# A change to a kernel

A Trainium2 kernel in raw Bass. Each change is traced through the code before it is run; then its result is given, and at the end why.

## The inputs

From the reference program:

~~~python
kernel_name = 'mk_xattn_ffn_d1_seqx_r4_0f6130'
~~~

The reference program's inputs, by name, type and shape:

~~~text
x: float32 [64, 128, 256]
ctx_768: float32 [64, 128, 192]
mask_BxS2_bk0: bool [64, 128]
L0_xattn_ln_x_g: float32 [192]
L0_xattn_ln_x_b: float32 [192]
L0_xattn_ln_l_g: float32 [256]
L0_xattn_ln_l_b: float32 [256]
L0_xattn_qn_g: float32 [64]
L0_xattn_kn_g: float32 [64]
L0_xattn_Wq: float32 [256, 256]
L0_xattn_Wkv: float32 [512, 192]
L0_xattn_Wlkv: float32 [512, 256]
L0_xattn_Wo: float32 [256, 256]
L0_xattn_bo: float32 [256]
L0_ffn_router_weight: float32 [32, 256]
L0_ffn_router_bias: float32 [32]
L0_ffn_gate_w: float32 [32, 128, 256]
L0_ffn_up_w: float32 [32, 128, 256]
L0_ffn_down_w: float32 [32, 256, 128]
L0_ffn_shared_gate_w: float32 [256, 256]
L0_ffn_shared_up_w: float32 [256, 256]
L0_ffn_shared_down_w: float32 [256, 256]
~~~

## The kernel

This version passes the check below. Parts that the changes do not touch are left out, as marked.

~~~python
import concourse.bass as bass
from concourse import mybir
from contextlib import ExitStack
P = 128
NB, D, DC = 64, 256, 192
H, DH = 4, 64
E, I, TOPK, NG = 32, 128, 4, 4
UNITS = NB // 2
T = NB * P
ROW = D + 2
TILES = (T * TOPK + E * (P - 1)) // P
SLOTS = 8
TILES = -(-TILES // SLOTS) * SLOTS
FILL = 4
NPT = -(-TILES // P)
KC = DC - P
LN_EPS, RMS_EPS = 1e-5, 1e-8
SCALE, ROUTE_SCALE = DH ** -0.5, 2.5
NEG = 1e30
BIG = 3e38
NOWHERE = T * TOPK + 7
class Unit:
    def __init__(self, i, par):
        self.i, self.par = i, par
        self.n = 2 * i + par
    def __add__(self, d):
        q, r = divmod(self.par + d, 2)
        return Unit(self.i + q, r)
    def exists(self):
        return not isinstance(self.n, int) or 0 <= self.n < UNITS
def ge(eng, sem, value):
    if isinstance(value, int) and value <= 0:
        return
    eng.wait_ge(sem, value)
def upto(value, cap):
    return min(value, cap) if isinstance(value, int) else value
def at(start, n):
    return slice(start, start + n) if isinstance(start, int) else bass.ds(start, n)
def steps_of_phase_a(eng, step, peeled=4):
    for s in range(4):
        step(Unit(s // 2, s % 2))
    with eng.Fori(2, (UNITS + 2 - peeled) // 2) as i:
        step(Unit(i, 0))
        step(Unit(i, 1))
    for s in range(UNITS + 2 - peeled, UNITS + 2):
        step(Unit(s // 2, s % 2))
def steps_of_phase_c(eng, step):
    for s in range(2):
        step(Unit(0, s))
    with eng.Fori(1, UNITS // 2 - 1) as i:
        step(Unit(i, 0))
        step(Unit(i, 1))
    for s in range(UNITS - 2, UNITS + 1):
        step(Unit(s // 2, s % 2))
RSQRT_STEPS = 8
N_LINKS = 4 + RSQRT_STEPS
G_LINKS, C_LINKS, R_LINKS = 8, 13, 23
H_LINKS = 2
K_LINKS = 1 + RSQRT_STEPS
BLANK_UNIT = 16 * 2 * TOPK // FILL
CONSTS = 20
MADE = 17
def build(nc, x, ctx, mask, ln_x_g, ln_x_b, ln_l_g, ln_l_b, qn_g, kn_g, wq, wkv, wlkv, wo, bo,
          rw, rb, gate, up, down, sgate, sup, sdown, out):
    fp32, bf16, i32, u8 = mybir.dt.float32, mybir.dt.bfloat16, mybir.dt.int32, mybir.dt.uint8
    ALU, ACT, AX = mybir.AluOpType, mybir.ActivationFunctionType, mybir.AxisListType.X
    lists = nc.dram_tensor("lists", [TILES * P, ROW], fp32).ap()
    expert_out = nc.dram_tensor("expert_out", [T * TOPK, D], fp32).ap()
    tile_table = nc.dram_tensor("tile_table", [NPT * P], i32).ap()
    with ExitStack() as c:
        def sb(name, shape, dt=fp32):
            return c.enter_context(nc.sbuf_tensor(name, shape, dt))
        def pb(name, shape):
            return c.enter_context(nc.psum_tensor(name, shape, fp32))
        def sem(name):
            return c.enter_context(nc.semaphore(name))
# ... lines 77 to 103 left out
        sq = part(2, 3 * D)
# ... lines 105 to 111 left out
        oT = part(D)
        vv = part(4 * 2, H, DH + 1)
        late = 2 * E + 2 * 2 * P + 2 * TOPK * E + 2 * TOPK * ROW
        assert used[0] <= E * 3 * D - late
        used[0] = E * 3 * D - late
        w_r = part(2, E)
# ... lines 118 to 127 left out
        ones_sq = sb("ones_sq", [P, P], bf16)
        tri = sb("tri", [P, P], bf16)
        gl, bl = sb("gl", [P, 2]), sb("bl", [P, 2])
        gx, bx = sb("gx", [P, 2]), sb("bx", [P, 2])
        gqk = sb("gqk", [P, 3])
        bo_b = sb("bo_b", [P, D])
        rb_b = sb("rb_b", [P, 1, E])
        stats = sb("stats", [P, 6, 6])
        mv = sb("mv", [P, 6, 2])
        va, ra, nb = sb("va", [P, 6]), sb("ra", [P, 6]), sb("nb", [P, 6])
        ss, rq = sb("ss", [P, 24]), sb("rq", [P, 24])
        ry, rt = sb("ry", [P, 6]), sb("rt", [P, 6])
        half, ky = sb("half", [P, 12]), sb("ky", [P, 2, 12])
        nmax = sb("nmax", [P, 2, H])
        rden = sb("rden", [P, H])
        esc = sb("esc", [P, 2, E])
        sc = sb("sc", [P, 2, E])
        sfc = sb("sfc", [P, 2, E])
        g8 = sb("g8", [P, 2, NG, 8])
        gs = sb("gs", [P, 2, 10])
        gr = sb("gr", [P, 2, 10])
        m8 = sb("m8", [P, 2, 8])
# ... lines 150 to 156 left out
        before = sb("before", [P, 2, E], bf16)
# ... lines 158 to 186 left out
        consts = sem("consts")
        made = sem("made")
        shared_in = sem("shared_in")
        gains = sem("gains")
        loaded = [sem("loaded0"), sem("loaded1")]
        mask_ready = sem("mask_ready")
        hats, xhat = sem("hats"), sem("xhat")
        t_x, t_c, t_k, t_q, t_n = sem("t_x"), sem("t_c"), sem("t_k"), sem("t_q"), sem("t_n")
        e_x, e_c, e_k, e_q, e_n = sem("e_x"), sem("e_c"), sem("e_k"), sem("e_q"), sem("e_n")
        pa_full, pb_full, pc_full = sem("pa_full"), sem("pb_full"), sem("pc_full")
        pa_free, pb_free, pc_free = sem("pa_free"), sem("pb_free"), sem("pc_free")
        sq_full, ss_done, scaled = sem("sq_full"), sem("ss_done"), [sem("scaled0"), sem("scaled1")]
        s_full, m_done, exp_done = sem("s_full"), sem("m_done"), sem("exp_done")
        pt_full, pt_ev = sem("pt_full"), sem("pt_ev")
        pv_full, on_done, ot_full, ot_ev = sem("pv_full"), sem("on_done"), sem("ot_full"), sem("ot_ev")
        y_full, y_done = sem("y_full"), sem("y_done")
        pay_x, lg_full, lg_exp = sem("pay_x"), sem("lg_full"), sem("lg_exp")
        ch_done, pos_full = sem("ch_done"), sem("pos_full")
        before_done = sem("before_done")
        rows_ready = sem("rows_ready")
        scat = [sem("scat0"), sem("scat1")]
        dI, dK, dN, dR, dS = sem("dI"), sem("dK"), sem("dN"), sem("dR"), sem("dS")
        q3, qH, weighed = sem("q3"), sem("qH"), sem("weighed")
        placed = sem("placed")
        biased = sem("biased")
        ranks_read = sem("ranks_read")
        table_made = sem("table_made")
        table_out, table_in = sem("table_out"), sem("table_in")
        dB = sem("dB")
        blank = [sem("blank0"), sem("blank1")]
        blank_start = sem("blank_start")
        weights_e = sem("weights_e")
# ... lines 219 to 239 left out
        block = c.enter_context(nc.Block())
        def apart(eng, sem, value):
            if isinstance(value, int):
                return ge(eng, sem, value)
            value = eng.to_reg(value)
            eng.wait_ge(made, MADE)
            eng.wait_ge(sem, value)
        def scaling(j):
            return (nqk[:, j, :].rearrange("p (g d) -> p g d", d=DH), raw[:, j, :].rearrange("p (g d) -> p g d", d=DH),
                    rq[:, 12 * j:12 * j + 12].rearrange("p (g o) -> p g o", o=1).to_broadcast([P, 12, DH]))
        def paid(u):
            return pay_last if isinstance(u.n, int) and u.n == UNITS - 1 else pay[:, 2 * u.par:2 * u.par + 2]
        def slots(u):
            return slot[:, 2 if paid(u) is pay_last else u.par]
        def arrived(t, n):
            return 16 * (t // SLOTS + 1) if isinstance(t, int) else 16 // SLOTS * (t - n) + 16
        def left(t, n):
            return 16 * (t // SLOTS) if isinstance(t, int) else 16 // SLOTS * (t - n)
        def rsqrt(link, y, v, g, t):
            link(nc.vector.tensor_scalar(g.bitcast(i32), v.bitcast(i32), -0.5, float(0x5f3759df), ALU.mult, ALU.add))
            link(nc.vector.tensor_tensor(t, g, g, ALU.mult))
            link(nc.vector.tensor_tensor(t, t, v, ALU.mult))
            link(nc.vector.scalar_tensor_tensor(t, t, -10.0 / 3.0, t, ALU.add, ALU.mult))
            link(nc.vector.scalar_tensor_tensor(g, t, 5.0, g, ALU.add, ALU.mult))
            link(nc.vector.scalar_tensor_tensor(t, g, -27.0 / 1024.0, g, ALU.mult, ALU.mult))
            link(nc.vector.tensor_tensor(t, t, v, ALU.mult))
            link(nc.vector.scalar_tensor_tensor(y, t, 9.0 / 16.0, g, ALU.add, ALU.mult))
        def col(v, a, b):
            return v[a:b].rearrange("(p o) -> p o", o=1)
        def wide(v):
            return v.rearrange("(a n) -> a n", a=1).to_broadcast([P, v.shape[0]])
        er = arena[:, 0:2 * 2 * TOPK * D].rearrange("p (a j k n) -> p a j k n", a=2, j=2, k=TOPK)
        used[0] = 2 * 2 * TOPK * D
# ... lines 273 to 278 left out
        def _(sp):
            def load(u):
                apart(sp, hats, u.n - 1)
                apart(sp, mask_ready, u.n - 1)
                sp.dma_start(x1[:, at(2 * u.n, 2), :],
# ... lines 284 to 307 left out
            def blank_pages(at_page, n, signal):
                for m in range(0, n, FILL):
                    sp.dma_start(lists[at((at_page + m) * P, FILL * P), :].rearrange("(k p) n -> p k n", p=P),
                                 pad[:, :, :]).then_inc(signal, 16)
            def blank_unit(u):
                apart(sp, blank[u.par], BLANK_UNIT * u.i)
                blank_pages(2 * TOPK * u.n + E, 2 * TOPK, blank[u.par])
            def step(s):
                if (s + 3).exists():
                    load(s + 3)
                if s.exists():
                    blank_unit(s)
            sp.wait_ge(made, MADE)
            load(Unit(1, 0))
            blank_pages(0, E, blank_start)
# ... lines 323 to 339 left out
            def load_tile(t, n):
                if not (isinstance(t, int) and t < SLOTS):
                    apart(sp, xst_full, t - SLOTS + 1)
                    apart(sp, dest_kept, t - SLOTS + 1)
                sp.dma_start(xs[n], lists[at(t * P, P), :]).then_inc(xs_in[n], 16)
            for n in range(SLOTS):
# ... lines 346 to 353 left out
            def load_er(u):
                apart(sp, dC, u.n - 1)
                sp.dma_start(er[:, u.par], er_d[:, at(2 * u.n, 2)]).then_inc(er_in[u.par], 16)
            load_er(Unit(0, 0))
# ... lines 358 to 361 left out
                load_er(Unit(i, 0))
                load_er(Unit(i, 1))
        @block.gpsimd
        def _(pool):
            pool.memset(ident[:, :], 0.0).then_inc(q3, 1)
            pool.memset(tri[:, :], 0.0).then_inc(q3, 1)
            pool.memset(ones_sq[:, :], 1.0).then_inc(made, 1)
            pool.memset(ones_row[:, :], 1.0).then_inc(made, 1)
            pool.memset(ones_e[:, :], 1.0).then_inc(made, 1)
            pool.memset(half[:, :], -0.5).then_inc(made, 1)
            pool.memset(mask_row[:, :, :, :, :], 0.0).then_inc(q3, 1)
            pool.memset(vv[:, :, :, :], 1.0).then_inc(made, 1)
            pool.memset(before[:, :, :], 0.0).then_inc(made, 1)
            pool.memset(gs[:, :, :], BIG).then_inc(made, 1)
            pool.memset(t36[:, :, :], BIG).then_inc(made, 1)
            pool.memset(pad[:, :, 0:D + 1], 0.0).then_inc(made, 1)
            pool.memset(pad[:, :, D + 1:ROW].bitcast(i32), NOWHERE).then_inc(made, 1)
            pool.memset(kept[:, :, :], 0.0).then_inc(made, 1)
            pool.memset(off[:, :, :], 0.0).then_inc(made, 1)
            pool.memset(given[:, :, :], 0.0).then_inc(made, 1)
            pool.iota(first[:, :], pattern=[[P * P, NPT]], base=0, channel_multiplier=P,
                      allow_small_or_imprecise_dtypes=True).then_inc(made, 1)
            pool.iota(place[:, :, :], pattern=[[P * TOPK, 2], [1, TOPK]], base=0,
                      channel_multiplier=TOPK).then_inc(made, 1)
            pool.wait_ge(q3, 3)
            pool.affine_select(out=ident[:, :], in_=ident[:, :], compare_op=ALU.not_equal, fill=1.0,
                               base=0, pattern=[[-1, P]], channel_multiplier=1).then_inc(made, 1)
            pool.affine_select(out=tri[:, :], in_=tri[:, :], compare_op=ALU.is_ge, fill=1.0,
                               base=0, pattern=[[-1, P]], channel_multiplier=1).then_inc(made, 1)
            pool.wait_ge(made, MADE)
            def mask_bias(u):
                apart(pool, loaded[u.par], 48 * (u.i + 1))
                apart(pool, s_full, 2 * (u.n - 1))
                pool.tensor_scalar(mask_row[0:1, u.par, :, 0, 0:P], mask_u8[0:1, u.par], NEG, -NEG,
                                   ALU.mult, ALU.add)
                pool.tensor_scalar(mask_row[0:1, u.par, :, 1, 0:P], mask_u8[0:1, u.par], NEG, -NEG,
                                   ALU.mult, ALU.add).then_inc(mask_ready, 1)
            def head_norms(u):
                v, y = ss[:, 0:12], rq[:, 0:12]
                n = [0]
                def link(ins):
                    n[0] += 1
                    ins.then_inc(qH, 1)
                    apart(pool, qH, H_LINKS * u.n + n[0])
                apart(pool, ss_done, 2 * u.n + 1)
                link(pool.tensor_scalar(v, v, 1.0 / DH, RMS_EPS * RMS_EPS, ALU.mult, ALU.max))
                link(pool.tensor_tensor(y, v, half[:, :], ALU.pow))
                assert n[0] == H_LINKS
            def scale_first(u):
                head_norms(u)
                apart(pool, pb_free, 2 * u.n + 1)
                apart(pool, t_q, u.n)
                pool.tensor_tensor(*scaling(0), ALU.mult).then_inc(scaled[0], 1)
            def add_bias(u):
                apart(pool, hats, u.n + 1)
                xu = x1[:, at(2 * u.n, 2), :]
                pool.tensor_tensor(xu, xu, bo_b[:, :].rearrange("p (o n) -> p o n", o=1).to_broadcast([P, 2, D]),
                                   ALU.add).then_inc(biased, 1)
            def places(u):
                apart(pool, pay_x, 2 * u.n + 2)
                apart(pool, placed, 2 * u.n)
                pool.tensor_copy(paid(u)[:, :, :, D + 1:ROW].bitcast(i32),
                                 place[:, :, :].rearrange("p j (k o) -> p j k o", o=1)).then_inc(placed, 1)
                apart(pool, placed, 2 * u.n + 1)
                pool.tensor_scalar(place[:, :, :], place[:, :, :], float(2 * P * TOPK), None, ALU.add)\
                    .then_inc(placed, 1)
            def weights(u):
                apart(pool, dR, R_LINKS * (u.n + 1))
                pool.tensor_tensor(paid(u)[:, :, :, D:D + 1],
                                   w4[:, :, :].rearrange("p j (k o) -> p j k o", o=1),
                                   wsum[:, :].rearrange("p (j k o) -> p j k o", k=1, o=1).to_broadcast([P, 2, TOPK, 1]),
                                   ALU.mult).then_inc(weighed, 1)
            def scatter(u):
                apart(pool, weighed, u.n + 1)
                apart(pool, rows_ready, u.n + 1)
                if isinstance(u.n, int) and u.n == 0:
                    pool.wait_ge(blank_start, 16 * E // FILL)
                apart(pool, blank[u.par], BLANK_UNIT * (u.i + 1))
                for j in range(2):
                    for k in range(TOPK):
                        pool.indirect_dma_start(
                            lists, bass.IndirectOffsetOnAxis(ap=slots(u)[:, j, k:k + 1], axis=0),
                            paid(u)[:, j, k, :], None).then_inc(scat[u.par], 16)
            def step(s):
                if (s + 1).exists():
                    scale_first(s + 1)
                if (s + 2).exists():
                    add_bias(s + 2)
                if (s + -2).exists():
                    places(s + -2)
                if (s + 2).exists():
                    mask_bias(s + 2)
                if (s + -2).exists():
                    weights(s + -2)
                    scatter(s + -2)
            mask_bias(Unit(0, 0))
            mask_bias(Unit(0, 1))
            scale_first(Unit(0, 0))
            add_bias(Unit(0, 0))
            add_bias(Unit(0, 1))
            steps_of_phase_a(pool, step)
            def keep_dest(t, n):
                apart(pool, xs_in[n], arrived(t, n))
                apart(pool, y_out[n], left(t, n))
                pool.tensor_copy(dest[:, n, :], xs[n][:, D:ROW].bitcast(i32)).then_inc(dest_kept, 1)
            def scatter_tile(t, n):
                apart(pool, dest_kept, t + 1)
                apart(pool, yy_done, t + 1)
                pool.indirect_dma_start(
                    expert_out, bass.IndirectOffsetOnAxis(ap=dest[:, n, 1:2], axis=0),
                    yy[n], None, bounds_check=T * TOPK - 1, oob_is_err=False).then_inc(y_out[n], 16)
            for t in range(SLOTS):
                keep_dest(t, t)
# ... lines 475 to 483 left out
        def _(pe):
            pe.wait_ge(consts, 16 * CONSTS)
            pe.wait_ge(made, MADE)
            def turn_inputs(u):
                pe.wait_ge(xhat, u.n + 1)
# ... lines 489 to 541 left out
            def turn_k(u, j):
                bank = ps[1 - j]
                pe.wait_ge(scaled[j], u.n + 1)
                if j == 0:
                    pe.wait_ge(e_c, u.n + 1)
# ... lines 547 to 553 left out
            def turn_q(u):
                pe.wait_ge(e_k, 2 * u.n + 1)
                for k in range(2):
                    for j in range(2):
                        m = pe.transpose(ps[1][:, k * D + j * P:k * D + (j + 1) * P],
                                         nqk[:, j, k * P:(k + 1) * P], ident[:, :])
                m.then_inc(t_q, 1)
            def scores(u, j):
                b = 2 * u.n + j
# ... lines 563 to 600 left out
            def out_proj(u, j):
                b = 2 * u.n + j
                pe.wait_ge(ot_ev, b + 1)
                pe.wait_ge(pb_free, upto(2 * u.n + 4, NB))
                for k in range(2):
                    m = pe.matmul(ps[2 + j][:, 0:D], oT[:, k * P:(k + 1) * P], w_o[:, k, :], start=k == 0, stop=k == 1)
# ... lines 607 to 629 left out
            def step(s):
                a, cc, r = s + 1, s + -1, s + -2
                if s.exists():
                    scores(s, 0)
                if a.exists():
                    project_q(a, 0)
                    project_kv(a, 0)
                    project_v(a, 0)
                if s.exists():
                    turn_probs(s, 0)
                if a.exists():
                    project_q(a, 1)
                if s.exists():
                    scores(s, 1)
                if a.exists():
                    project_kv(a, 1)
                if s.exists():
                    mix_values(s, 0)
                    turn_probs(s, 1)
                    turn_o(s, 0)
                if a.exists():
                    project_v(a, 1)
                if a.exists():
                    turn_k(a, 0)
                if s.exists():
                    mix_values(s, 1)
                if r.exists():
                    positions(r)
                if cc.exists():
                    turn_n1(cc)
                if s.exists():
                    out_proj(s, 0)
                    turn_o(s, 1)
                if a.exists():
                    turn_k(a, 1)
                if cc.exists():
                    logits(cc)
                if a.exists():
                    turn_q(a)
                if s.exists():
                    out_proj(s, 1)
                if (s + 2).exists():
                    turn_inputs(s + 2)
# ... lines 673 to 707 left out
            def expert(t):
                return pe.value_load(tab[0:1, at(t, 1)], min_val=0, max_val=E - 1)
# ... lines 710 to 756 left out
            def step(s):
                if s.exists():
                    shared_up(s, 0)
                if (s + -1).exists():
                    shared_down(s + -1)
                if (s + 1).exists():
                    shared_turn(s + 1)
                if s.exists():
                    shared_up(s, 1)
# ... lines 766 to 768 left out
        def _(act):
            act.wait_ge(made, MADE)
            def normalise(u):
                act.wait_ge(dN, N_LINKS * (u.n + 1))
                ge(act, t_x, u.n)
                for j in range(2):
                    a = act.activation(x_hat[:, j, :], x1[:, at(2 * u.n + j, 1), :].rearrange("p a n -> p (a n)"),
                                       ACT.Identity, bias=nb[:, j:j + 1], scale=ra[:, j:j + 1])
                a.then_inc(xhat, 1)
                ge(act, t_c, u.n)
                for j in range(2):
                    a = act.activation(c_hat[:, j, :], c_in[:, u.par, j, :],
                                       ACT.Identity, bias=nb[:, 2 + j:3 + j], scale=ra[:, 2 + j:3 + j])
                a.then_inc(hats, 1)
            def rows_to_scatter(u, j):
                if j == 0:
                    act.wait_ge(dN, N_LINKS * (u.n + 4))
                    if paid(u) is not pay_last:
                        ge(act, scat[u.par], 128 * u.i)
                act.activation(paid(u)[:, j, :, 0:D], x1[:, at(2 * u.n + j, 1), :].to_broadcast([P, TOPK, D]),
                               ACT.Identity, bias=nb[:, 4 + j:5 + j], scale=ra[:, 4 + j:5 + j]).then_inc(pay_x, 1)
            def inputs(u):
                act.wait_ge(t_x, u.n + 1)
                ge(act, pc_full, 2 * u.n)
                for k in range(2):
                    a = act.activation(lnT[:, k, :], ps[0][:, k * D:(k + 1) * D], ACT.Identity,
                                       bias=bl[:, k:k + 1], scale=gl[:, k:k + 1])
                a.then_inc(e_x, 1)
                act.wait_ge(t_c, u.n + 1)
                act.activation(cT[:, 0, :], ps[1][:, 0:D], ACT.Identity, bias=bx[:, 0:1], scale=gx[:, 0:1])
                act.activation(cT[0:KC, 1, :], ps[1][0:KC, D:2 * D], ACT.Identity,
                               bias=bx[0:KC, 1:2], scale=gx[0:KC, 1:2]).then_inc(e_c, 1)
            def projected_q(u, j):
                b = 2 * u.n + j
                act.wait_ge(pa_full, b + 1)
                ge(act, ss_done, b - 1)
                act.activation(sq[:, j, 0:2 * D], ps[2][:, :], ACT.Square)
                ge(act, scaled[j], u.n)
                act.activation(raw[:, j, 0:2 * D], ps[2][:, :], ACT.Copy).then_inc(pa_free, 1)
            def projected_kv(u, j):
                b = 2 * u.n + j
                act.wait_ge(pb_full, b + 1)
                act.activation(sq[:, j, 2 * D:3 * D], ps[3][:, 0:D], ACT.Square).then_inc(sq_full, 1)
                act.activation(raw[:, j, 2 * D:3 * D], ps[3][:, 0:D], ACT.Copy)
                ge(act, pv_full, 2 * u.n - 3 + j)
                act.activation(vv[:, 4 * u.par + 2 * j, :, 0:DH],
                               ps[3][:, D:2 * D].rearrange("p (h d) -> p h d", d=DH), ACT.Copy).then_inc(pb_free, 1)
            def values_copy(u, j):
                b = 2 * u.n + j
                act.wait_ge(pc_full, b + 1)
                act.activation(vv[:, 4 * u.par + 2 * j + 1, :, 0:DH],
                               ps[4][:, 0:D].rearrange("p (h d) -> p h d", d=DH), ACT.Copy).then_inc(pc_free, 1)
            def exps(u, j):
                b = 2 * u.n + j
                act.wait_ge(m_done, b + 1)
                ge(act, pt_full, b - 1)
                for g in range(H):
                    a = act.activation(probs[:, j, g, :], psS[:, g // 2, g % 2], ACT.Exp,
                                       bias=nmax[:, j, g:g + 1])
                a.then_inc(exp_done, 1)
            def probs_copy(u, j):
                b = 2 * u.n + j
                act.wait_ge(pt_full, b + 1)
                ge(act, pv_full, b - 1)
                for key in range(2):
                    a = act.activation(probsT[:, j, key, :], psS[:, key].rearrange("p a n -> p (a n)"), ACT.Copy)
                a.then_inc(pt_ev, 1)
            def o_copy(u, j):
                b = 2 * u.n + j
                act.wait_ge(ot_full, b + 1)
                ge(act, y_full, b)
                act.activation(oT, psO[:, 0:D], ACT.Copy).then_inc(ot_ev, 1)
            def n1_copy(u):
                act.wait_ge(t_n, u.n + 1)
                ge(act, lg_full, u.n)
                act.activation(n1T.rearrange("p k n -> p (k n)"), ps[0][:, :], ACT.Copy).then_inc(e_n, 1)
            def logit_exp(u):
                act.wait_ge(lg_full, u.n + 1)
                ge(act, ch_done, u.n)
                act.activation(esc[:, :, :].rearrange("p j e -> p (j e)"), ps[4][:, D:D + 2 * E], ACT.Exp,
                               scale=-1.0).then_inc(lg_exp, 1)
            def k_copy(u, j):
                act.wait_ge(t_k, 2 * u.n + j + 1)
                ge(act, s_full, 2 * (u.n - 2) + j + 1)
                act.activation(kT[:, 2 * u.par + j].rearrange("p k n -> p (k n)"), ps[1 - j][:, :], ACT.Copy)\
                   .then_inc(e_k, 1)
            def q_copy(u):
                act.wait_ge(t_q, u.n + 1)
                act.activation(qT[:, u.par].rearrange("p k j n -> p (k j n)"), ps[1][:, :], ACT.Copy,
                               scale=gqk[:, 0:1]).then_inc(e_q, 1)
            def step(s):
                a, cc = s + 1, s + -1
                if s.exists():
                    exps(s, 0)
                if a.exists():
                    projected_q(a, 0)
                    projected_kv(a, 0)
                    values_copy(a, 0)
                if s.exists():
                    probs_copy(s, 0)
                if (s + 2).exists():
                    normalise(s + 2)
                if a.exists():
                    projected_q(a, 1)
                if s.exists():
                    exps(s, 1)
                if cc.exists():
                    rows_to_scatter(cc, 0)
                if a.exists():
                    projected_kv(a, 1)
                if s.exists():
                    probs_copy(s, 1)
                    o_copy(s, 0)
                if a.exists():
                    values_copy(a, 1)
                if cc.exists():
                    rows_to_scatter(cc, 1)
                if a.exists():
                    k_copy(a, 0)
                if cc.exists():
                    n1_copy(cc)
                if s.exists():
                    o_copy(s, 1)
                if a.exists():
                    k_copy(a, 1)
                if cc.exists():
                    logit_exp(cc)
                if a.exists():
                    q_copy(a)
                if (s + 2).exists():
                    inputs(s + 2)
            normalise(Unit(0, 0))
            act.wait_ge(consts, 16 * CONSTS)
            inputs(Unit(0, 0))
            normalise(Unit(0, 1))
            for j in range(2):
                projected_q(Unit(0, 0), j)
                projected_kv(Unit(0, 0), j)
                values_copy(Unit(0, 0), j)
            k_copy(Unit(0, 0), 0)
            k_copy(Unit(0, 0), 1)
            act.wait_ge(gains, 2)
            q_copy(Unit(0, 0))
            inputs(Unit(0, 1))
            steps_of_phase_a(act, step)
            act.wait_ge(table_in, 16)
            act.wait_ge(weights_e, 16 * 6)
            def rows_copy(t, n, e):
                act.wait_ge(xst_full, t + 1)
# ... lines 918 to 921 left out
            def gate_silu(t, n):
                act.wait_ge(gu_full, t + 1)
                ge(act, hh_done, t - 3)
                act.activation(sg[:, n % 4, :], ps[2 + n % 2][:, 0:P], ACT.Silu).then_inc(sg_done, 1)
            def expert(t):
                return act.value_load(tab[0:1, at(t, 1)], min_val=0, max_val=E - 1)
# ... lines 928 to 945 left out
            def turned(u):
                act.wait_ge(nt_full, u.n + 1)
                ge(act, sgu_full, 2 * (u.n - 1))
                act.activation(ncT[:, u.par].rearrange("p k n -> p (k n)"), ps[0][:, :], ACT.Copy).then_inc(nt_ev, 1)
            def shared_silu(u, mm):
                act.wait_ge(sgu_full, 2 * u.n + mm + 1)
                ge(act, sh_done, 2 * (u.n - 2) + mm + 1)
                act.activation(shs[:, u.par, mm, :], ps[1 + 2 * mm][:, 0:D], ACT.Silu).then_inc(ssg_done, 1)
            def store(u):
                act.wait_ge(res_done, 2 * u.n + 2)
                act.dma_start(out_d[:, at(2 * u.n, 2), :], res[:, u.par]).then_inc(stored[u.par], 16)
            def step(s):
                if s.exists():
                    shared_silu(s, 0)
                if (s + 1).exists():
                    turned(s + 1)
                if s.exists():
                    shared_silu(s, 1)
                if (s + -1).exists():
                    store(s + -1)
# ... lines 966 to 970 left out
        def _(dve):
            dve.wait_ge(made, MADE)
            def chain(order, per_unit, u):
                n = [0]
                def link(ins, before_plain=False):
                    n[0] += 1
                    ins.then_inc(order, 1)
                    (apart if before_plain else ge)(dve, order, per_unit * u.n + n[0])
                return link, n
            def parts_of(run):
                return run.exists(), (run + -3).exists()
            def input_statistics(run):
                apart(dve, loaded[run.par], 48 * (run.i + 1))
                for j in range(2):
                    dve.bn_stats(stats[:, j, :], x1[:, at(2 * run.n + j, 1), :].rearrange("p a n -> p (a n)"))
                    m = dve.bn_stats(stats[:, 2 + j, :], c_in[:, run.par, j, :])
                m.then_inc(dI, 1)
            def x1_statistics(run):
                link, n = chain(dN, N_LINKS, run)
                new, old = parts_of(run)
                if old:
                    u = run + -3
                    apart(dve, y_done, 2 * u.n + 2)
                    for j in range(2):
                        m = dve.bn_stats(stats[:, 4 + j, :], x1[:, at(2 * u.n + j, 1), :].rearrange("p a n -> p (a n)"))
                    link(m, True)
                else:
                    link(dve.bn_stats(stats[:, 4, :], c_in[:, run.par, 0, :]), True)
                if new:
                    apart(dve, dI, run.n + 1)
                for j in range(0 if new else 4, 6 if old else 4):
                    m = dve.bn_aggr(mv[:, j, :], stats[:, j, :])
                link(m)
            def deviations(run):
                link, n = chain(dN, N_LINKS, run)
                n[0] = 2
                new, old = parts_of(run)
                if new:
                    dve.tensor_scalar(va[:, 0:2], mv[:, 0:2, 1], 1.0 + LN_EPS, LN_EPS * LN_EPS, ALU.mult, ALU.add)
                lo, hi = 2 if new else 4, 6 if old else 4
                link(dve.tensor_scalar(va[:, lo:hi], mv[:, lo:hi, 1], LN_EPS, None, ALU.add))
                lo = 0 if new else 4
                ge(dve, hats, upto(run.n, UNITS))
                ge(dve, pay_x, 2 * (run.n - 3))
                rsqrt(link, ra[:, lo:hi], va[:, lo:hi], ry[:, lo:hi], rt[:, lo:hi])
                if old:
                    u = run + -3
                    dve.tensor_copy(mr[:, at(2 * u.n, 2), 0:1], mv[:, 4:6, 0:1])
                    dve.tensor_copy(mr[:, at(2 * u.n, 2), 1:2], ra[:, 4:6].rearrange("p (j o) -> p j o", o=1))
                link(dve.scalar_tensor_tensor(nb[:, lo:hi], mv[:, lo:hi, 0], -1.0, ra[:, lo:hi], ALU.mult, ALU.mult))
                assert n[0] == N_LINKS
            def square_sums(u, j):
                b = 2 * u.n + j
                dve.wait_ge(sq_full, b + 1)
                ge(dve, scaled[j], u.n)
                dve.tensor_reduce(ss[:, 12 * j:12 * j + 12], sq[:, j, :].rearrange("p (g d) -> p g d", d=DH), AX, ALU.add)\
                   .then_inc(ss_done, 1)
            def maxima(u, j):
                b = 2 * u.n + j
                dve.wait_ge(s_full, b + 1)
                ge(dve, exp_done, b - 1)
                dve.tensor_reduce(nmax[:, j, :], psS[:, :, :, :].rearrange("p r k n -> p (r k) n"), AX, ALU.max,
                                  negate=True).then_inc(m_done, 1)
            def normalise_o(u, j):
                b = 2 * u.n + j
                dve.wait_ge(pv_full, b + 1)
                ge(dve, ot_full, b)
                o = psO[:, 0:H * (DH + 1)].rearrange("p (g d) -> p g d", d=DH + 1)
                dve.reciprocal(rden[:, :], o[:, :, DH]).then_inc(dS, 1)
                dve.wait_ge(dS, b + 1)
                dve.tensor_tensor(o_n.rearrange("p (k r d) -> p r k d", k=2, r=2),
                                  o[:, :, 0:DH].rearrange("p (r k) d -> p r k d", k=2),
                                  rden[:, :].rearrange("p (r k o) -> p r k o", k=2, o=1).to_broadcast([P, 2, 2, DH]),
                                  ALU.mult).then_inc(on_done, 1)
            def residual(u, j):
                b = 2 * u.n + j
                dve.wait_ge(y_full, b + 1)
                dve.wait_ge(biased, u.n + 1)
                xb = x1[:, at(b, 1), :].rearrange("p a n -> p (a n)")
                dve.tensor_tensor(xb, xb, ps[2 + j][:, 0:D], ALU.add).then_inc(y_done, 1)
            def scale_second(u):
                link, n = chain(dK, K_LINKS, u)
                v = ss[:, 12:24]
                dve.wait_ge(ss_done, 2 * u.n + 2)
                link(dve.tensor_scalar(v, v, 1.0 / DH, RMS_EPS * RMS_EPS, ALU.mult, ALU.max))
                rsqrt(link, rq[:, 12:24], v, ky[:, 0, :], ky[:, 1, :])
                assert n[0] == K_LINKS
                dve.wait_ge(pb_free, 2 * u.n + 2)
                ge(dve, t_q, u.n)
                dve.tensor_tensor(*scaling(1), ALU.mult).then_inc(scaled[1], 1)
            def top_scores(u):
                link, n = chain(dR, R_LINKS, u)
                dve.wait_ge(lg_exp, u.n + 1)
                link(dve.tensor_scalar(esc[:, :, :], esc[:, :, :], 1.0, None, ALU.add))
                link(dve.reciprocal(sc[:, :, :], esc[:, :, :]))
                link(dve.tensor_tensor(sfc[:, :, :], sc[:, :, :], rb_b[:, :, :].to_broadcast([P, 2, E]), ALU.add), True)
                for j in range(2):
                    for g in range(NG):
                        m = dve.max(g8[:, j, g, :], sfc[:, j, 8 * g:8 * g + 8])
                link(m)
            def best_groups(u):
                link, n = chain(dR, R_LINKS, u)
                n[0] = G_LINKS // 2
                link(dve.tensor_tensor(gs[:, :, 0:NG], g8[:, :, :, 0], g8[:, :, :, 1], ALU.add), True)
                for j in range(2):
                    m = dve.max(m8[:, j, :], gs[:, j, :])
                link(m, True)
                for j in range(2):
                    m = dve.match_replace(gr[:, j, :], m8[:, j, :], gs[:, j, :], -BIG)
                link(m)
                link(dve.tensor_tensor(gm[:, :, :], gr[:, :, 0:NG], gs[:, :, 0:NG], ALU.not_equal))
            def best_experts(u):
                link, n = chain(dR, R_LINKS, u)
                n[0] = G_LINKS
                for j in range(2):
                    m = dve.tensor_tensor(t36[:, j, 0:E].rearrange("p (g e) -> p g e", g=NG),
                                          sfc[:, j, :].rearrange("p (g e) -> p g e", g=NG),
                                          gm[:, j, :].rearrange("p (g o) -> p g o", o=1).to_broadcast([P, NG, E // NG]),
                                          ALU.mult)
                link(m, True)
                for j in range(2):
                    m = dve.max(n8[:, j, :], t36[:, j, :])
                link(m, True)
                for j in range(2):
                    m = dve.match_replace(r36[:, j, :], n8[:, j, :], t36[:, j, :], -BIG)
                link(m)
# ... lines 1097 to 1115 left out
            def assign(u):
# ... lines 1117 to 1122 left out
                link(dve.tensor_scalar(need[:, 0, :], need_i[:, :], 7, 7, ALU.logical_shift_right, ALU.logical_shift_left))
                dve.tensor_scalar(wsum[:, :], wsum[:, :], 1e-20, 1.0 / ROUTE_SCALE, ALU.add, ALU.mult)
                link(dve.tensor_tensor(new[:, :, :], need[:, :, :], kept[:, :, :], ALU.subtract))
                dve.reciprocal(wsum[:, :], wsum[:, :])
                link(dve.tensor_tensor_scan(given[:, u.par, :], ones_e[:, :], new[:, 0, :],
                                            given[:, 1 - u.par, E - 1:E], ALU.mult, ALU.add))
                link(dve.tensor_tensor(off_n[:, :, :], given[:, u.par:u.par + 1, :], need[:, :, :], ALU.subtract))
                link(dve.tensor_tensor(delta[:, :, :], off_n[:, :, :], off[:, :, :], ALU.subtract))
                dve.tensor_tensor(later[:, :, :], later[:, :, :], delta[:, :, :].to_broadcast(both), ALU.mult)
                link(dve.scalar_tensor_tensor(moved[:, :, :], new[:, :, :], 0.0, delta[:, :, :], ALU.is_gt, ALU.mult))
                dve.tensor_tensor(code[:, :, :], code[:, :, :], later[:, :, :], ALU.add)
                dve.tensor_tensor(off[:, :, :], off[:, :, :], moved[:, :, :], ALU.add)
                dve.tensor_copy(kept[:, :, :], need[:, :, :])
                link(dve.tensor_copy(history[:, at(u.n, 1), :], given[:, u.par:u.par + 1, :]))
                link(dve.tensor_tensor(code2[:, :, :], code[:, :, :], chosen[:, u.par], ALU.mult), True)
                for j in range(2):
                    m = dve.max(c8[:, j, :], code2[:, j, :])
                link(m)
                for j in range(2):
# ... lines 1142 to 1144 left out
                link(m)
                dve.tensor_scalar(slots(u), c8[:, :, 0:TOPK], -1.0, None, ALU.add).then_inc(rows_ready, 1)
                assert n[0] == R_LINKS, n[0]
            def step(s):
                a, r = s + 1, s + -2
                run = s + 2
                if s.exists():
                    maxima(s, 0)
                if any(parts_of(run)):
                    x1_statistics(run)
                    deviations(run)
                if a.exists():
                    square_sums(a, 0)
                if r.exists():
                    top_scores(r)
                if s.exists():
                    maxima(s, 1)
                if r.exists():
                    best_groups(r)
                    best_experts(r)
                if s.exists():
                    normalise_o(s, 0)
                if r.exists():
                    choose_experts(r)
                if a.exists():
                    square_sums(a, 1)
                if a.exists():
                    scale_second(a)
                if s.exists():
                    normalise_o(s, 1)
                if r.exists():
                    read_ranks(r)
                if s.exists():
                    residual(s, 0)
                if r.exists():
                    assign(r)
                if s.exists():
                    residual(s, 1)
                if (s + 3).exists():
                    input_statistics(s + 3)
            input_statistics(Unit(0, 0))
            x1_statistics(Unit(0, 0))
            deviations(Unit(0, 0))
            dve.wait_ge(consts, 16 * CONSTS)
            dve.tensor_tensor(gqk[:, 0:1], gqk[:, 1:2], gqk[:, 2:3], ALU.mult).then_inc(gains, 1)
            dve.wait_ge(gains, 1)
            dve.tensor_scalar(gqk[:, 0:1], gqk[:, 0:1], SCALE, None, ALU.mult).then_inc(gains, 1)
            dve.wait_ge(gains, 2)
            input_statistics(Unit(0, 1))
            x1_statistics(Unit(0, 1))
            deviations(Unit(0, 1))
            for j in range(2):
                square_sums(Unit(0, 0), j)
            scale_second(Unit(0, 0))
            input_statistics(Unit(1, 0))
            steps_of_phase_a(dve, step, peeled=6)
            for q in range(NPT):
                m = dve.tensor_scalar(hist_j[:, :], history[:, :, :].rearrange("p u e -> p (u e)"), first[:, q:q + 1],
                                      0.0, ALU.is_le, ALU.add, accum_out=page_e[:, q:q + 1])
                m.then_inc(dB, 1)
                dve.wait_ge(dB, q + 1)
            dve.tensor_copy(page_i[:, :], page_e[:, :]).then_inc(dB, 1)
            dve.wait_ge(dB, NPT + 1)
            dve.tensor_scalar(tab_pc[:, :], page_i[:, :], E - 1, None, ALU.bitwise_and).then_inc(table_made, 1)
            def hidden(t, n):
                dve.wait_ge(sg_done, t + 1)
                ge(dve, dn_full, t - 3)
                dve.tensor_tensor(hh[:, n % 4, :], sg[:, n % 4, :], ps[2 + n % 2][:, P:2 * P], ALU.mult)\
                   .then_inc(hh_done, 1)
            dbank = [psS[:, 0].rearrange("p a n -> p (a n)"), psS[:, 1].rearrange("p a n -> p (a n)")]
            def weigh_result(t, n):
                dve.wait_ge(dn_full, t + 1)
                dve.wait_ge(dest_kept, t + 1)
                ge(dve, y_out[n], left(t, n))
                dve.tensor_scalar(yy[n], dbank[n % 2][:, 0:D], dest[:, n, 0:1].bitcast(fp32), None, ALU.mult)\
                   .then_inc(yy_done, 1)
            def tile_step(t, n):
# ... lines 1222 to 1244 left out
            def sum_rows(u):
                dve.wait_ge(er_in[u.par], 16 * (u.i + 1))
                dve.tensor_tensor(e2, er[:, u.par, :, 0:2, :], er[:, u.par, :, 2:4, :], ALU.add).then_inc(dC, 1)
                dve.wait_ge(dC, u.n + 1)
                dve.tensor_tensor(esum, e2[:, :, 0, :], e2[:, :, 1, :], ALU.add).then_inc(dD, 1)
                dve.wait_ge(dD, 2 * u.n + 1)
                ge(dve, stored[u.par], 16 * u.i)
                dve.tensor_tensor(res[:, u.par], esum, x1[:, at(2 * u.n, 2), :], ALU.add).then_inc(dD, 1)
                dve.wait_ge(dD, 2 * u.n + 2)
            def add_shared(u):
# ... lines 1255 to 1258 left out
            def step(s):
                if s.exists():
                    shared_hidden(s, 0)
                if (s + -1).exists():
                    sum_rows(s + -1)
                if s.exists():
                    shared_hidden(s, 1)
                if (s + -1).exists():
                    add_shared(s + -1)
                if (s + 2).exists():
                    norm_again(s + 2)
# ... lines 1270 to 1273 left out
def kernel(x, ctx_768, mask_BxS2_bk0, L0_xattn_ln_x_g, L0_xattn_ln_x_b, L0_xattn_ln_l_g, L0_xattn_ln_l_b,
# ... lines 1275 to 1280 left out
    def by_chunk(w):
        return np.asarray(w).transpose(2, 0, 1).reshape(2, P, E, I).transpose(1, 0, 2, 3)
# ... lines 1283 to 1295 left out
    args = [nc.dram_tensor(f"in_{k}", v.shape, mybir.dt.from_np(v.dtype), kind="ExternalInput").ap()
            for k, v in arrays.items()]
    out = nc.dram_tensor("out_0", (NB, P, D), mybir.dt.float32, kind="ExternalOutput").ap()
# ... lines 1299 to 1303 left out
~~~

## The check

Each version is built for the chip and then run in the instruction-level simulator with its race detector on. The run must end, and the outputs must be finite and agree with the reference within bounds. A version can fail by a data race, a semaphore race, a deadlock, NaN or inf, wrong values, a read of memory that it has not written, or a refusal by the build. The simulator fills memory that was never written with NaN and refuses most reads of bytes that still belong to an earlier tile. The race detector takes semaphore waits and drains, with what follows from them, as order. Queue order serves between TensorE's matmuls and transposes, except in the row-tile case below; on another engine it does not order a compute instruction's write after an earlier compute instruction's read, whatever the distance. It also counts as data races, when nothing orders them, two engines on one PSUM bank and 32-partition quadrant, reads included; two matmuls from different row tiles of one tiling mode into one bank and quadrant; and two Pool instructions in which different Q7 cores both read or both write the same 16 partitions, the cores being counted from each operand's start partition. A wait on an engine's compute instruction covers its earlier compute instructions. Most reads of SBUF or PSUM bytes last written under another tensor's name are refused, padding included.

## Change 1, to the kernel above

~~~diff
--- before.py
+++ after.py
@@ -55,11 +55,10 @@
 RSQRT_STEPS = 8
 N_LINKS = 4 + RSQRT_STEPS
 G_LINKS, C_LINKS, R_LINKS = 8, 13, 23
-H_LINKS = 2
 K_LINKS = 1 + RSQRT_STEPS
 BLANK_UNIT = 16 * 2 * TOPK // FILL
 CONSTS = 20
-MADE = 17
+MADE = 16
 def build(nc, x, ctx, mask, ln_x_g, ln_x_b, ln_l_g, ln_l_b, qn_g, kn_g, wq, wkv, wlkv, wo, bo,
           rw, rb, gate, up, down, sgate, sup, sdown, out):
     fp32, bf16, i32, u8 = mybir.dt.float32, mybir.dt.bfloat16, mybir.dt.int32, mybir.dt.uint8
@@ -134,10 +133,10 @@
         rb_b = sb("rb_b", [P, 1, E])
         stats = sb("stats", [P, 6, 6])
         mv = sb("mv", [P, 6, 2])
-        va, ra, nb = sb("va", [P, 6]), sb("ra", [P, 6]), sb("nb", [P, 6])
-        ss, rq = sb("ss", [P, 24]), sb("rq", [P, 24])
-        ry, rt = sb("ry", [P, 6]), sb("rt", [P, 6])
-        half, ky = sb("half", [P, 12]), sb("ky", [P, 2, 12])
+        va, ra, nb = sb("va", [P, 18]), sb("ra", [P, 18]), sb("nb", [P, 6])
+        ss, rq = sb("ss", [P, 12]), sb("rq", [P, 12])
+        ry, rt = sb("ry", [P, 18]), sb("rt", [P, 18])
+        ky = sb("ky", [P, 2, 12])
         nmax = sb("nmax", [P, 2, H])
         rden = sb("rden", [P, H])
         esc = sb("esc", [P, 2, E])
@@ -206,7 +205,7 @@
         rows_ready = sem("rows_ready")
         scat = [sem("scat0"), sem("scat1")]
         dI, dK, dN, dR, dS = sem("dI"), sem("dK"), sem("dN"), sem("dR"), sem("dS")
-        q3, qH, weighed = sem("q3"), sem("qH"), sem("weighed")
+        q3, weighed = sem("q3"), sem("weighed")
         placed = sem("placed")
         biased = sem("biased")
         ranks_read = sem("ranks_read")
@@ -246,7 +245,7 @@
             eng.wait_ge(sem, value)
         def scaling(j):
             return (nqk[:, j, :].rearrange("p (g d) -> p g d", d=DH), raw[:, j, :].rearrange("p (g d) -> p g d", d=DH),
-                    rq[:, 12 * j:12 * j + 12].rearrange("p (g o) -> p g o", o=1).to_broadcast([P, 12, DH]))
+                    (ra[:, 6:18] if j == 0 else rq).rearrange("p (g o) -> p g o", o=1).to_broadcast([P, 12, DH]))
         def paid(u):
             return pay_last if isinstance(u.n, int) and u.n == UNITS - 1 else pay[:, 2 * u.par:2 * u.par + 2]
         def slots(u):
@@ -368,7 +367,6 @@
             pool.memset(ones_sq[:, :], 1.0).then_inc(made, 1)
             pool.memset(ones_row[:, :], 1.0).then_inc(made, 1)
             pool.memset(ones_e[:, :], 1.0).then_inc(made, 1)
-            pool.memset(half[:, :], -0.5).then_inc(made, 1)
             pool.memset(mask_row[:, :, :, :, :], 0.0).then_inc(q3, 1)
             pool.memset(vv[:, :, :, :], 1.0).then_inc(made, 1)
             pool.memset(before[:, :, :], 0.0).then_inc(made, 1)
@@ -396,22 +394,6 @@
                                    ALU.mult, ALU.add)
                 pool.tensor_scalar(mask_row[0:1, u.par, :, 1, 0:P], mask_u8[0:1, u.par], NEG, -NEG,
                                    ALU.mult, ALU.add).then_inc(mask_ready, 1)
-            def head_norms(u):
-                v, y = ss[:, 0:12], rq[:, 0:12]
-                n = [0]
-                def link(ins):
-                    n[0] += 1
-                    ins.then_inc(qH, 1)
-                    apart(pool, qH, H_LINKS * u.n + n[0])
-                apart(pool, ss_done, 2 * u.n + 1)
-                link(pool.tensor_scalar(v, v, 1.0 / DH, RMS_EPS * RMS_EPS, ALU.mult, ALU.max))
-                link(pool.tensor_tensor(y, v, half[:, :], ALU.pow))
-                assert n[0] == H_LINKS
-            def scale_first(u):
-                head_norms(u)
-                apart(pool, pb_free, 2 * u.n + 1)
-                apart(pool, t_q, u.n)
-                pool.tensor_tensor(*scaling(0), ALU.mult).then_inc(scaled[0], 1)
             def add_bias(u):
                 apart(pool, hats, u.n + 1)
                 xu = x1[:, at(2 * u.n, 2), :]
@@ -443,8 +425,6 @@
                             lists, bass.IndirectOffsetOnAxis(ap=slots(u)[:, j, k:k + 1], axis=0),
                             paid(u)[:, j, k, :], None).then_inc(scat[u.par], 16)
             def step(s):
-                if (s + 1).exists():
-                    scale_first(s + 1)
                 if (s + 2).exists():
                     add_bias(s + 2)
                 if (s + -2).exists():
@@ -456,7 +436,6 @@
                     scatter(s + -2)
             mask_bias(Unit(0, 0))
             mask_bias(Unit(0, 1))
-            scale_first(Unit(0, 0))
             add_bias(Unit(0, 0))
             add_bias(Unit(0, 1))
             steps_of_phase_a(pool, step)
@@ -866,12 +845,12 @@
                     values_copy(a, 0)
                 if s.exists():
                     probs_copy(s, 0)
+                if a.exists():
+                    projected_q(a, 1)
+                if s.exists():
+                    exps(s, 1)
                 if (s + 2).exists():
                     normalise(s + 2)
-                if a.exists():
-                    projected_q(a, 1)
-                if s.exists():
-                    exps(s, 1)
                 if cc.exists():
                     rows_to_scatter(cc, 0)
                 if a.exists():
@@ -900,11 +879,11 @@
             normalise(Unit(0, 0))
             act.wait_ge(consts, 16 * CONSTS)
             inputs(Unit(0, 0))
-            normalise(Unit(0, 1))
             for j in range(2):
                 projected_q(Unit(0, 0), j)
                 projected_kv(Unit(0, 0), j)
                 values_copy(Unit(0, 0), j)
+            normalise(Unit(0, 1))
             k_copy(Unit(0, 0), 0)
             k_copy(Unit(0, 0), 1)
             act.wait_ge(gains, 2)
@@ -1001,30 +980,42 @@
                 for j in range(0 if new else 4, 6 if old else 4):
                     m = dve.bn_aggr(mv[:, j, :], stats[:, j, :])
                 link(m)
-            def deviations(run):
+            def square_sums(u, j):
+                b = 2 * u.n + j
+                dve.wait_ge(sq_full, b + 1)
+                dve.tensor_reduce(va[:, 6:18] if j == 0 else ss[:, :],
+                                  sq[:, j, :].rearrange("p (g d) -> p g d", d=DH), AX, ALU.add).then_inc(ss_done, 1)
+                dve.wait_ge(ss_done, b + 1)
+            def norms(run):
                 link, n = chain(dN, N_LINKS, run)
                 n[0] = 2
                 new, old = parts_of(run)
+                heads = run + -1
                 if new:
                     dve.tensor_scalar(va[:, 0:2], mv[:, 0:2, 1], 1.0 + LN_EPS, LN_EPS * LN_EPS, ALU.mult, ALU.add)
                 lo, hi = 2 if new else 4, 6 if old else 4
-                link(dve.tensor_scalar(va[:, lo:hi], mv[:, lo:hi, 1], LN_EPS, None, ALU.add))
+                if hi > lo:
+                    m = dve.tensor_scalar(va[:, lo:hi], mv[:, lo:hi, 1], LN_EPS, None, ALU.add)
+                if heads.exists():
+                    square_sums(heads, 0)
+                    v = va[:, 6:18]
+                    m = dve.tensor_scalar(v, v, 1.0 / DH, RMS_EPS * RMS_EPS, ALU.mult, ALU.max)
+                link(m)
                 lo = 0 if new else 4
+                top = 18 if heads.exists() else hi
                 ge(dve, hats, upto(run.n, UNITS))
                 ge(dve, pay_x, 2 * (run.n - 3))
-                rsqrt(link, ra[:, lo:hi], va[:, lo:hi], ry[:, lo:hi], rt[:, lo:hi])
+                rsqrt(link, ra[:, lo:top], va[:, lo:top], ry[:, lo:top], rt[:, lo:top])
                 if old:
                     u = run + -3
                     dve.tensor_copy(mr[:, at(2 * u.n, 2), 0:1], mv[:, 4:6, 0:1])
                     dve.tensor_copy(mr[:, at(2 * u.n, 2), 1:2], ra[:, 4:6].rearrange("p (j o) -> p j o", o=1))
                 link(dve.scalar_tensor_tensor(nb[:, lo:hi], mv[:, lo:hi, 0], -1.0, ra[:, lo:hi], ALU.mult, ALU.mult))
                 assert n[0] == N_LINKS
-            def square_sums(u, j):
-                b = 2 * u.n + j
-                dve.wait_ge(sq_full, b + 1)
-                ge(dve, scaled[j], u.n)
-                dve.tensor_reduce(ss[:, 12 * j:12 * j + 12], sq[:, j, :].rearrange("p (g d) -> p g d", d=DH), AX, ALU.add)\
-                   .then_inc(ss_done, 1)
+            def scale_first(u):
+                dve.wait_ge(pb_free, 2 * u.n + 1)
+                ge(dve, t_q, u.n)
+                dve.tensor_tensor(*scaling(0), ALU.mult).then_inc(scaled[0], 1)
             def maxima(u, j):
                 b = 2 * u.n + j
                 dve.wait_ge(s_full, b + 1)
@@ -1050,10 +1041,9 @@
                 dve.tensor_tensor(xb, xb, ps[2 + j][:, 0:D], ALU.add).then_inc(y_done, 1)
             def scale_second(u):
                 link, n = chain(dK, K_LINKS, u)
-                v = ss[:, 12:24]
-                dve.wait_ge(ss_done, 2 * u.n + 2)
+                v = ss[:, :]
                 link(dve.tensor_scalar(v, v, 1.0 / DH, RMS_EPS * RMS_EPS, ALU.mult, ALU.max))
-                rsqrt(link, rq[:, 12:24], v, ky[:, 0, :], ky[:, 1, :])
+                rsqrt(link, rq[:, :], v, ky[:, 0, :], ky[:, 1, :])
                 assert n[0] == K_LINKS
                 dve.wait_ge(pb_free, 2 * u.n + 2)
                 ge(dve, t_q, u.n)
@@ -1152,13 +1142,13 @@
                     maxima(s, 0)
                 if any(parts_of(run)):
                     x1_statistics(run)
-                    deviations(run)
-                if a.exists():
-                    square_sums(a, 0)
+                    norms(run)
+                if a.exists():
+                    scale_first(a)
+                if s.exists():
+                    maxima(s, 1)
                 if r.exists():
                     top_scores(r)
-                if s.exists():
-                    maxima(s, 1)
                 if r.exists():
                     best_groups(r)
                     best_experts(r)
@@ -1184,7 +1174,7 @@
                     input_statistics(s + 3)
             input_statistics(Unit(0, 0))
             x1_statistics(Unit(0, 0))
-            deviations(Unit(0, 0))
+            norms(Unit(0, 0))
             dve.wait_ge(consts, 16 * CONSTS)
             dve.tensor_tensor(gqk[:, 0:1], gqk[:, 1:2], gqk[:, 2:3], ALU.mult).then_inc(gains, 1)
             dve.wait_ge(gains, 1)
@@ -1192,9 +1182,9 @@
             dve.wait_ge(gains, 2)
             input_statistics(Unit(0, 1))
             x1_statistics(Unit(0, 1))
-            deviations(Unit(0, 1))
-            for j in range(2):
-                square_sums(Unit(0, 0), j)
+            norms(Unit(0, 1))
+            scale_first(Unit(0, 0))
+            square_sums(Unit(0, 0), 1)
             scale_second(Unit(0, 0))
             input_statistics(Unit(1, 0))
             steps_of_phase_a(dve, step, peeled=6)
~~~

### Trace

1. Hunks in order.
- Constants: `H_LINKS` goes, `MADE` becomes 16.
- Buffers: `va`, `ra`, `ry`, `rt` grow from 6 to 18 columns; `ss`, `rq` shrink from 24 to 12; `half` goes.
- Semaphores: `qH` goes.
- `scaling(0)` reads `ra[:, 6:18]`; `scaling(1)` reads all of `rq`.
- Pool: the `half` memset, `head_norms`, `scale_first` and their calls go.
- ACT: `normalise(s + 2)` moves behind `exps(s, 1)`; in the prologue `normalise(Unit(0, 1))` moves behind unit 0's projections.
- DVE: `deviations` becomes `norms`, which takes `square_sums(heads, 0)` with `heads = run + -1`, and runs one rsqrt over `lo:top`.
- DVE: a new `scale_first`; `scale_second` uses the smaller buffers; step order and prologue change.

2. Does `MADE = 16` match the increments? They are: ones_sq, ones_row, ones_e (3), vv, before, gs, t36 (7), pad twice (9), kept, off, given (12), first, place (14), ident, tri (16). The three memsets on `q3` are not counted. The count matches.

3. Do the removed Pool blocks strand a wait? `qH` was used only in `head_norms`. `scaled[0]` is now incremented by the DVE `scale_first`, once per unit, so `ge(act, scaled[j], u.n)` and `pe.wait_ge(scaled[j], u.n + 1)` keep their counts. Pool's `add_bias`, `places`, `weights` and `scatter` carry their own waits. Nothing is stranded there.

4. `square_sums` counts: j=0 of unit 0 brings `ss_done` to 1 and waits for `b + 1` = 1; j=1 brings it to 2. In step s, unit a = s+1 gives 2a+1 within `norms`, then 2a+2 before `scale_second`. ACT's `ge(act, ss_done, b - 1)` therefore sees the old numbering, and covers overwriting `sq[:, j]` after its reader. The dropped `dve.wait_ge(ss_done, 2 * u.n + 2)` is replaced by the wait at the end of `square_sums`. This agrees.

5. Does the steady state deadlock? In step s, DVE does `maxima(s, 0)`, then `norms(s+2)`, which needs `sq_full` 2(s+1)+1. ACT gives that in `projected_kv(a, 0)`, after `exps(s, 0)`, which needs only `maxima(s, 0)`. `ge(dve, hats, run.n)` = s+2 comes from `normalise(s+1)` in ACT's previous step. `ge(dve, pay_x, 2 * (run.n - 3))` = 2(s-1) comes from earlier steps. ACT's `exps(s, 1)` now precedes `normalise(s + 2)` and needs `maxima(s, 1)`, which DVE issues after `norms` and `scale_first`. `scale_first` needs `pb_free` 2a+1, also from `projected_kv(a, 0)`, and `t_q` a, from `turn_q(s)` one PE step earlier. No cycle appears in the printed lines.

6. Prologue: `norms(Unit(0, 1))` waits for `sq_full` 1. ACT now does unit 0's projections before `normalise(Unit(0, 1))`, which needs `dN` 24. The projections wait on PE, whose prologue is left out; whether it calls `turn_inputs` for unit 1 before unit 0's projections cannot be seen. ACT's own order is consistent with DVE's.

7. Same-engine overwrites. `scale_first(a)` reads `ra[:, 6:18]`; the next `norms` writes it in the last rsqrt link. Between them `scale_second` makes links, each with `ge(dve, order, ...)` on a later DVE instruction, and a wait on an engine's compute instruction covers its earlier compute instructions. The Trainium skill's VectorE page says the DRAIN alone does not make a same-engine read-after-write safe, and by the check queue order on VectorE does not order a compute instruction's write after an earlier compute instruction's read, so these waits matter, and they are present. For `scale_first`'s read of fresh `ra`, the final `nb` link is waited on first. That pair is ordered.

8. Which columns does the joint rsqrt read, and who writes them? Its call is `rsqrt(link, ra[:, lo:top], va[:, lo:top], ry[:, lo:top], rt[:, lo:top])`. Trips by hand:
- run 0: new, not old (run-3 = -3), heads = -1 absent. `lo, hi` = 2, 4; `va[:, 0:2]` and `va[:, 2:4]` are written. Then lo = 0, top = 4. All four columns are written.
- run 1 (prologue): new, not old (run-3 = -2), heads = 0 exists. Writes: `va[:, 0:2]`, `va[:, 2:4]`, and `va[:, 6:18]` from `square_sums`. Then lo = 0 and top = 18, so the rsqrt reads columns 0 to 17. Columns 4 and 5 lie inside.
- run 2 (step 0): run-3 = -1, the same picture.
- run 3: old exists, hi = 6, and `va[:, 2:6]` is written, so the hole closes.
- run 32 (step 30): not new, old = 29, heads = 31; lo = 4, top = 18, all written.
- run 33: heads = 32 absent; lo = 4, top = 6, fine.

9. Does anything write `va[:, 4:6]` before run 1? `x1_statistics` without `old` writes only the dummy `stats[:, 4, :]`; its aggregation covers j in 0..3, so it does not touch `va`. The visible Pool memsets do not name `va`: `ident`, `tri`, ones, masks, `vv`, `before`, `gs`, `t36`, `pad`, `kept`, `off`, `given`. DVE's printed prologue before run 1 writes `va` only in run 0, columns 0:4. Before the change the range was `lo:hi` = 0:4 at run 1, so the two columns were not read there. No printed line fills them. `va` is a named buffer of its own, so no other name's write can serve.

10. What does the read do? The first link, `tensor_scalar(g.bitcast(i32), v.bitcast(i32), ...)`, already takes columns 4 and 5 as input. The third, `tensor_tensor(t, t, v, ALU.mult)`, multiplies by the NaN fill. The bad `ra[:, 4:6]` would not reach an output: `nb` uses `lo:hi` = 0:4, `scaling(0)` uses 6:18, and run 3 overwrites columns 4:6 before `rows_to_scatter` reads them. The values at the output would survive, yet the check counts the read itself, and NaN is produced only after it.

11. Remaining places. `if hi > lo` always holds when `norms` is called, so `m` is defined. `ra[:, 6:18]` broadcast to `[P, 12, DH]` has twelve columns, the same as `rq`. Operands are SBUF fp32 on VectorE, legal. In the loop, s = 4..27 on DVE, so run reaches 29 and all parts exist.

12. Weighing: the synchronisation closes as far as it is printed, with the PE prologue as the unseen part. The fault certain on every schedule is the first-trip read of `va[:, 4:6]` in `norms(Unit(0, 1))`, repeated at run 2. The forecast is a failure by reading never-written memory, with its NaN as the second way to report the same event.

Verdict before the run: it reads memory that it has not written, or goes out of bounds (chance of passing: 5 in 100).

### Result

The version read memory that it had not written, or went out of bounds.

~~~text
RuntimeError: Attempt to read data for sbuf tensor va (id: 28) accessed memory that's partially uninitialized
~~~

## Trying a fix

Steps 8 and 9 found this fault. The message's `va` (id 28, a tensor number) is "partially uninitialized" in columns 4 and 5 of the 0:18 read in `norms(Unit(0, 1))`. One fill before DVE starts serves run 1 and run 2 alike.

~~~diff
--- before.py
+++ after.py
@@ -59,5 +59,5 @@
 BLANK_UNIT = 16 * 2 * TOPK // FILL
 CONSTS = 20
-MADE = 16
+MADE = 17
 def build(nc, x, ctx, mask, ln_x_g, ln_x_b, ln_l_g, ln_l_b, qn_g, kn_g, wq, wkv, wlkv, wo, bo,
           rw, rb, gate, up, down, sgate, sup, sdown, out):
@@ -368,4 +368,5 @@
             pool.memset(ones_row[:, :], 1.0).then_inc(made, 1)
             pool.memset(ones_e[:, :], 1.0).then_inc(made, 1)
+            pool.memset(va[:, :], 1.0).then_inc(made, 1)
             pool.memset(mask_row[:, :, :, :, :], 0.0).then_inc(q3, 1)
             pool.memset(vv[:, :, :, :], 1.0).then_inc(made, 1)
~~~

Pool fills all 18 columns of `va`, and DVE waits for `made` at 17 before its first write there, so the two engines are ordered. Columns 4 and 5 hold 1.0 until run 3 replaces them. The count becomes 17 increments against `MADE = 17`. The remaining risk is a second fault behind this one, most likely the left-out PE prologue against ACT's later `normalise(Unit(0, 1))`; its order probably fits. Chance of passing: 83 in 100.

The patched version passed the check.

The run confirms that filling `va` removes the refusal and that no second fault stood behind it in the simulator; the patched version was not run on a chip. The patch cures the fault that the check names: the bytes are written before they are read. It gives up no part of the change, but every wait for `made` now includes one more memset. By the printed lines, filling `va[:, 4:6]` alone would do; that was not run. The forecast's order of the PE prologue was a guess at left-out lines.

## Why change 1 failed

The deciding rule, that VectorE's arithmetic may not read unwritten bytes, comes from the check and holds even where the result is discarded. Before the change, `rsqrt` ended at `hi`, so it took only columns that the same run had just written.

The code suggests only the checker objects: `ra[:, 4:6]` is used only where `old` holds, after `va[:, 2:6]` or `va[:, 4:6]` is rewritten, and the operations are per column. A chip run of the failing version: not run.

The trace in hindsight. Steps 8 and 9 decided it, and they hold. Recounted: 16 `made` increments before the patch and 17 after it, `dN` 24 for `normalise(Unit(0, 1))`, DVE loop steps 4 to 27. Step 5 says that `exps(s, 0)` needs only `maxima(s, 0)`, which is too narrow: it also has `ge(act, pt_full, b - 1)`, a wait on an earlier PE step, so its conclusion stands. Step 6 rested on the left-out PE prologue; the patched version leaves the order of waits as it was apart from one more `made` increment, and it passed, so the open doubt about a deadlock there is settled for the simulator. The repeat at run 2 named in step 12 was not reached in the failing run, because the first read stopped it.

To carry over. When separate per-column computations are merged into one call over a contiguous range, list which columns have been written by each first trip and check that the range holds no column still unwritten, even where that column's result is discarded.
